# A change to a kernel

A Trainium2 kernel in raw Bass. Each change is traced through the code before it is run; then its result is given, and at the end why.

## The inputs

From the reference program:

~~~python
kernel_name = 'mk_adaln_d2_jaxref_r8_61f287'
~~~

The reference program's inputs, by name, type and shape:

~~~text
L0_attn_hidden_states: float32 [4, 256, 256]
L0_attn_Wz: float32 [256, 4096]
L0_attn_Wx: float32 [256, 4096]
L0_attn_WB: float32 [256, 1024]
L0_attn_WC: float32 [256, 1024]
L0_attn_Wdt: float32 [256, 64]
L0_attn_conv_w: float32 [6144, 4]
L0_attn_conv_b: float32 [6144]
L0_attn_dt_bias: float32 [64]
L0_attn_A_log: float32 [64]
L0_attn_D: float32 [64]
L0_attn_norm_w: float32 [4096]
L0_attn_Wout: float32 [4096, 256]
L0_ffn_gate_w: float32 [16, 256]
L0_ffn_w_gate: float32 [16, 256, 176]
L0_ffn_w_up: float32 [16, 256, 176]
L0_ffn_w_down: float32 [16, 176, 256]
L0_ffn_ws_gate: float32 [256, 352]
L0_ffn_ws_up: float32 [256, 352]
L0_ffn_ws_down: float32 [352, 256]
L0_c: float32 [4, 256]
L0_wmod: float32 [256, 1536]
L1_attn_Wq: float32 [256, 256]
L1_attn_Wk: float32 [256, 256]
L1_attn_Wv: float32 [256, 256]
L1_attn_Wo: float32 [256, 256]
L1_ffn_router_w: float32 [16, 256]
L1_ffn_router_bias: float32 [16]
L1_ffn_expert_gate_w: float32 [16, 128, 256]
L1_ffn_expert_up_w: float32 [16, 128, 256]
L1_ffn_expert_down_w: float32 [16, 256, 128]
L1_ffn_shared_gate_w: float32 [128, 256]
L1_ffn_shared_up_w: float32 [128, 256]
L1_ffn_shared_down_w: float32 [256, 128]
L1_c: float32 [4, 256]
L1_wmod: float32 [256, 1536]
~~~

## The kernel

This version passes the check below. Parts that the changes do not touch are left out, as marked.

~~~python
from contextlib import ExitStack
import concourse.bass as bass
from concourse import mybir
F32 = mybir.dt.float32
F32R = mybir.dt.float32r
U32 = mybir.dt.uint32
ALU = mybir.AluOpType
ACT = mybir.ActivationFunctionType
AX = mybir.AxisListType.X
P = 128
B, S, D = 4, 256, 256
NT = B * S // P
KD = D // P
HEADS, HD, GROUPS, NST = 64, 64, 8, 128
HG = HEADS // GROUPS
GC = HG * HD
XT = GC // P
# ... lines 18 to 21 left out
NIS = IS // IT
E1, F1, K1 = 16, 128, 4
AH, DH = 16, 16
EPS = 1e-5
CT = (INTER + 2 * GROUPS * NST) // P
# ... lines 27 to 34 stand in the diff
    with ExitStack() as ctx:
        def sb(name, shape, dt=F32):
            return ctx.enter_context(nc.sbuf_tensor(name, shape, dt))
        def sem(name):
            return ctx.enter_context(nc.semaphore(name))
        bank = [ctx.enter_context(nc.psum_tensor(f"bank{i}", [P, 512], F32)) for i in range(8)]
        const = sb("const", [P, C_ALL])
        ident = const[:, C_ID:C_ID + P]
        tri_gt = const[:, C_GT:C_GT + P]
        tri_le = const[:, C_LE:C_LE + P]
        ones = const[:, C_ONE:C_ONE + P]
# ... lines 46 to 48 left out
        iota = const[:, C_IOTA:C_IOTA + P]
        rope = const[:, C_ROPE:C_ALL].rearrange("p (s c d) -> p s c d", s=2, c=2)
        x = sb("x", [P, NT, D])
# ... lines 52 to 58 stand in the diff
        mv = sb("mv", [P, NT, 2])
        rstd = sb("rstd", [P, NT])
        std = sb("std", [P, NT])
        nmr = sb("nmr", [P, NT])
        y_acc = sb("y_acc", [P, NT, D])
# ... lines 64 to 68 left out
            def take(*shape, parts=P):
                n = 1
                for s in shape:
                    n *= s
                assert at[0] + n <= size, at[0] + n
                v = arena[0:parts, at[0]:at[0] + n]
                at[0] += n
                if len(shape) == 1:
                    return v
                names = "abcd"[:len(shape)]
                return v.rearrange("p (" + " ".join(names) + ") -> p " + " ".join(names),
                                   **{c: s for c, s in zip(names, shape)})
# ... lines 81 to 84 left out
        norm_h = sem("norm_h")
# ... lines 86 to 156 left out
        take = carver()
# ... lines 158 to 161 left out
        w_out = take(2, XT, D)
# ... lines 163 to 165 left out
        norm_w = cols[:, (TAPS + 1) * CT:(TAPS + 1) * CT + INTER // P]
        d_col = cols[:, COLS - 2 * KD * B - INTER // P:COLS - 2 * KD * B]
        c_t = cols[:, COLS - 2 * KD * B:COLS]
# ... lines 169 to 198 stand in the diff
        mrow = take_t(2, 6 * D, parts=B)
        wdt = take_t(KD, HEADS)
        tmp = [take_t(NT * HEADS) for _ in range(7)]
        dt_t = take_t(NT * P, parts=HEADS)
        conv_raw = take_t(P * TAPS, parts=CT)
        conv_w_raw = conv_raw.rearrange("t (p k) -> t k p", k=TAPS)
        conv_b_raw = take_t(P, parts=CT)
        norm_w_raw = take_t(P, parts=INTER // P)
        d_raw = take_t(HG // XT, parts=INTER // P)
# ... lines 208 to 219 stand in the diff
        parts = ((raw_x, w_x), (raw_b, w_b), (raw_c, w_c), (raw_z, w_z))
        def load_group(eng, g):
            for raw, nm, n in ((raw_x, "L0_attn_Wx", GC), (raw_b, "L0_attn_WB", NST), (raw_c, "L0_attn_WC", NST),
                               (raw_z, "L0_attn_Wz", GC)):
                eng.dma_start(raw, A[nm][:, g * n:(g + 1) * n].rearrange("(k p) n -> p k n", p=P)).then_inc(ld_a, 16)
# ... lines 225 to 230 stand in the diff
                nc.scalar.copy(w[:, g % 2, 0], raw).then_inc(act_whi, 1)
        def split_lo(pool, g):
            for i_, (raw, w) in enumerate(parts):
                pool.wait_ge(act_whi, NW * g + i_ + 1)
                nc.gpsimd.tensor_tensor(w[:, g % 2, 1], raw, w[:, g % 2, 0].bitcast(F32),
                                        ALU.subtract).then_inc(pool_wlo, 1)
        mod_bank = (bank[2], bank[3], bank[7])
        dt_bank = (bank[4], bank[6])
        def mod_final(dve, layer):
# ... lines 240 to 243 left out
            nc.vector.tensor_scalar(row[:, D:2 * D], b0[0:B, D:2 * D], 1.0, None, ALU.add).then_inc(mod_chain, 1)
# ... lines 245 to 258 left out
        with nc.Block() as block:
            @block.sync
            def _(sp):
# ... lines 262 to 267 left out
                sp.dma_start(const[:, :], A["const"]).then_inc(ld_const, 16)
                sp.dma_start(wmod[:, 0], A["L0_wmod"].rearrange("(k p) n -> p k n", p=P)).then_inc(ld_mod, 16)
                sp.dma_start(x[:, :, :], x_in).then_inc(ld_x, 16)
                sp.dma_start(wmod[:, 1], A["L1_wmod"].rearrange("(k p) n -> p k n", p=P)).then_inc(ld_mod1, 16)
                sp.dma_start(wdt, A["L0_attn_Wdt"].rearrange("(k p) n -> p k n", p=P)).then_inc(ld_row, 16)
                sp.dma_start(a_log, A["L0_attn_A_log"].partition_broadcast(P)).then_inc(ld_row, 16)
                sp.dma_start(dt_bias, A["L0_attn_dt_bias"].partition_broadcast(P)).then_inc(ld_row, 16)
# ... lines 275 to 277 left out
                for layer in range(2):
                    sp.wait_ge(mod_chain, MC * (layer + 1))
                    sp.dma_start(rows[layer], mrow[:, layer]).then_inc(st_mod, 16)
                    if layer == 0:
                        sp.wait_ge(st_mod, 16)
# ... lines 283 to 288 stand in the diff
                nc.scalar.copy(cols, bank[6][:, 0:COLS]).then_inc(act_cols, 1)
                act.wait_ge(act_cols, 1)
                nc.scalar.activation(cs[:, :], c_t, ACT.Silu).then_inc(act_cs, 1)
                norm_act(act, 0)
                act.wait_ge(ld_row, 48)
                nc.scalar.copy(wdt_r[:, 0], wdt).then_inc(act_wdt, 1)
                norm_act_copy(act, 0, bank[0:2])
                for th in range(2):
                    act.wait_ge(pe_dt, th + 1)
                    nc.scalar.copy(dt_t[:, th * 512:(th + 1) * 512], dt_bank[th][0:HEADS, :]).then_inc(act_wdt, 1)
                act.wait_ge(dve_alog, 1)
                nc.scalar.activation(a_log, a_log, ACT.Exp).then_inc(act_exp, 1)
# ... lines 301 to 312 stand in the diff
                pe.wait_ge(ld_conv, 96)
                for k in range(TAPS):
                    nc.tensor.transpose(bank[6][:, k * CT:(k + 1) * CT], conv_w_raw[:, k, :], ident[0:CT, 0:CT])
                nc.tensor.transpose(bank[6][:, TAPS * CT:(TAPS + 1) * CT], conv_b_raw, ident[0:CT, 0:CT])
# ... lines 317 to 319 left out
                pe.wait_ge(dve_dw, 1)
# ... lines 321 to 325 left out
                last.then_inc(pe_cols, 1)
                pe.wait_ge(ld_mod, 16)
# ... lines 328 to 340 left out
                pe.wait_ge(dve_wdt, 1)
                for th in range(2):
                    pe.wait_ge(norm_hT, NT // 4 * (th + 1))
                    tok = slice(th * 512, (th + 1) * 512)
                    for k in range(KD):
                        last = mm3(dt_bank[th][0:HEADS, :], (wdt_r[:, 0, k, :], wdt_r[:, 1, k, :]),
                                   (hT_hi[:, k, tok], hT_lo[:, k, tok]), k == 0, k == KD - 1)
                    last.then_inc(pe_dt, 1)
                pe.wait_ge(act_wdt, 3)
                for t in range(NT):
# ... lines 351 to 363 stand in the diff
                nc.vector.tensor_copy(d_wide.rearrange("t (a d) -> t a d", d=HD),
# ... lines 365 to 371 stand in the diff
                dve.wait_ge(ld_x, 16)
                for t in range(NT):
                    norm_stats(0, t)
                norm_dve(dve, 0)
                dve.wait_ge(act_wdt, 1)
                nc.vector.tensor_tensor(wdt_r[:, 1], wdt, wdt_r[:, 0].bitcast(F32), ALU.subtract).then_inc(dve_wdt, 1)
                norm_dve_lo(dve, 0, bank[0:2])
                mod_final(dve, 1)
                dve.wait_ge(pe_dt, 3)
                v3 = [t_.rearrange("p (t n) -> p t n", t=NT) for t_ in tmp]
                nc.vector.tensor_tensor(v3[0], bank[5][:, :].rearrange("p (t n) -> p t n", t=NT),
                                        bc(dt_bias.unsqueeze(1), [P, NT, HEADS]), ALU.add).then_inc(dt_chain, 1)
                dve.wait_ge(dt_chain, 1)
                nc.vector.scalar_tensor_tensor(out=tmp[1], in0=tmp[0], scalar=-1.0, in1=tmp[0],
                                               op0=ALU.mult, op1=ALU.min).then_inc(dt_chain, 1)
# ... lines 387 to 393 left out
                dve.wait_ge(dt_chain, 6)
                nc.vector.tensor_tensor(tmp[5], tmp[4], tmp[4], ALU.mult).then_inc(dt_chain, 1)
                dve.wait_ge(dt_chain, 7)
                nc.vector.tensor_scalar(tmp[6], tmp[5], 1.0 / 13, None, ALU.mult).then_inc(dt_chain, 1)
                n = 8
                for odd in (11, 9, 7, 5, 3):
                    dve.wait_ge(dt_chain, n)
                    nc.vector.scalar_tensor_tensor(out=tmp[6], in0=tmp[6], scalar=1.0 / odd, in1=tmp[5],
                                                   op0=ALU.add, op1=ALU.mult).then_inc(dt_chain, 1)
                    n += 1
                dve.wait_ge(dt_chain, n)
                nc.vector.scalar_tensor_tensor(out=tmp[6], in0=tmp[6], scalar=1.0, in1=tmp[4],
                                               op0=ALU.add, op1=ALU.mult).then_inc(dt_chain, 1)
                dve.wait_ge(dt_chain, n + 1)
                dtf = dt.rearrange("p t n -> p (t n)")
# ... lines 409 to 436 stand in the diff
            return proj[(5 * i + k) % 2]
        def tiles(ap):
            return ap.rearrange("p (m t) -> p m t", m=XT)
# ... lines 440 to 451 stand in the diff
                    g, b = i // B, i % B
                    if b == 0 and k_ == 0:
                        pe.wait_ge(pool_wlo, NW * (g + 1))
                    if k_ < 2:
                        if i:
                            pe.wait_ge(act_sg, 2 * (i - 1) + k_ + 1)
                    else:
                        pe.wait_ge(dve_conv, 3 * i + k_ - 1)
                    tok = slice(b * S, (b + 1) * S)
                    for half in range(2):
                        m = 2 * k_ + half if k_ < 3 else 2 * (k_ - 3) + half
                        w_ = (w_x if m < XT else w_b if m == XT else w_c) if k_ < 3 else w_z
                        w = w_[:, g % 2, :, :, m * P:(m + 1) * P] if m < XT else w_[:, g % 2]
                        for k in range(KD):
                            last = mm3(pair_of(i, k_)[:, half * S:(half + 1) * S], (w[:, 0, k, :], w[:, 1, k, :]),
# ... lines 467 to 510 stand in the diff
                    for c in range(2):
                        last = nc.tensor.matmul(TB[:, 3 * P + c:3 * P + c + 1], sq[:, 0, c * P:(c + 1) * P],
                                                ones[:, 0:1], start=True, stop=True)
                    last.then_inc(pe_out, 1)
                for k_ in range(5):
                    project(0, k_)
                for i in range(STEPS):
                    more = i + 1 < STEPS
                    v = xc[:, i % 2]
                    if more:
                        project(i + 1, 0)
# ... lines 522 to 529 stand in the diff
                    if i:
# ... lines 531 to 571 stand in the diff
                def tap(i, p_):
                    act.wait_ge(pe_conv, 3 * i + p_ + 1)
# ... lines 574 to 580 left out
                def silu(i, p_):
                    act.wait_ge(dve_conv, 3 * i + p_ + 1)
                    if i >= 2 and p_ == 0:
                        act.wait_ge(pe_xt, 2 * (i - 1))
                        act.wait_ge(dve_y, XT * (i - 1))
                    nc.scalar.activation(xc[:, i % 2, 2 * p_:2 * p_ + 2, :], acc[:, p_], ACT.Silu).then_inc(act_xc, 1)
                def gate(i, k):
                    act.wait_ge(pe_gate, 2 * i + k + 1)
                    if i >= 2:
# ... lines 590 to 615 stand in the diff
                gate(0, 0)
                gate(0, 1)
                for i in range(STEPS):
                    more = i + 1 < STEPS
                    if more:
                        tap(i + 1, 0)
# ... lines 622 to 682 stand in the diff
                    pool.wait_ge(act_sq, i + 1)
# ... lines 684 to 699 stand in the diff
                        pool.wait_ge(ld_o[g % 2], 16 * (g // 2 + 1))
                        nc.gpsimd.tensor_tensor(w_out[:, g % 2], w_out[:, g % 2],
                                                bc(norm_w[:, XT * g:XT * (g + 1)].unsqueeze(2), [P, XT, D]),
# ... lines 703 to 711 stand in the diff
            def _(dve):
                def conv_rest(i, p_):
                    n0 = 6 * (3 * i + p_)
                    dve.wait_ge(act_tap, 6 * i + 2 * p_ + 2)
                    for j in range(6):
# ... lines 717 to 720 left out
                        nc.vector.scalar_tensor_tensor(
                            out=acc[:, p_, m % 2, sh:], in0=pair_of(i, p_)[:, (m % 2) * S:(m % 2 + 1) * S - sh],
                            scalar=conv_w[:, ct, TAPS - 1 - sh:TAPS - sh], in1=acc[:, p_, m % 2, sh:],
# ... lines 724 to 750 stand in the diff
                    nc.vector.tensor_copy(ss[:, 2 * b:2 * b + 2, i // B], TB[:, 3 * P:3 * P + 2]).then_inc(dve_out, 1)
                    if i >= B:
                        dve.wait_ge(dve_out, 2 * (i - B) + 2)
                    ya = y_acc[:, 2 * b:2 * b + 2, :]
                    nc.vector.tensor_tensor(ya, OB[:, :].rearrange("p (c d) -> p c d", c=2), ya,
                                            ALU.add).then_inc(dve_out, 1)
                for p_ in range(3):
                    conv_rest(0, p_)
# ... lines 759 to 787 stand in the diff
        wu = take(2, 4, KD, I0)
        wd = take(2, 4, 2, D, parts=IT)
        wsg = take(KD, IS)
        wsu = take(KD, IS)
        wsd = take(NIS, D, parts=IT)
# ... lines 793 to 806 left out
        takeh = carver(halves, HALVES)
        slot = takeh(NT, 4, P)
# ... lines 809 to 816 left out
        cum = take(NT - 1, E0)
# ... lines 818 to 825 left out
        NQ = E0 // 4
# ... lines 827 to 845 left out
        with nc.Block() as block:
            @block.sync
            def _(sp):
# ... lines 849 to 853 left out
                for eq in range(NQ):
# ... lines 855 to 861 left out
                    e4, r_ = slice(4 * eq, 4 * eq + 4), eq % 2
# ... lines 863 to 866 left out
            def _(pe):
# ... lines 868 to 874 left out
                def shared_up(u):
                    th, j = u // NIS, u % NIS
# ... lines 877 to 1079 left out
            def _(dve):
# ... lines 1081 to 1162 left out
                for eq in range(NQ):
                    more = eq + 1 < NQ
# ... lines 1165 to 1177 left out
                    for t in range(NT):
# ... lines 1179 to 1182 left out
                        if eq:
                            dve.wait_ge(dve_y, u - NT + 1)
                        nc.vector.tensor_tensor(y_acc[:, t, :], bank[6 + t % 2][:, 0:D], y_acc[:, t, :],
                                                ALU.add).then_inc(dve_y, 1)
        take = carver()
        w_raw = take(4, 2, D)
        prob_sb = take(4, 512)
        takeh = carver(halves, HALVES)
        w_t = takeh(3, 2, KD, D)
        w_o = takeh(2, 4, D)
# ... lines 1193 to 1200 stand in the diff
        prob_t = w_raw.rearrange("p a b c -> p a (b c)")
        mx = take(4, 4)
        nmx = take(4, 4)
        rs = take(NT, AH)
        rrs = take(NT, AH)
        otmp = take(D)
        W1 = 3 * D
# ... lines 1208 to 1212 left out
        def load_experts(eng, e0, e1):
            e = slice(e0, e1)
            eng.dma_start(w1_raw[:, e, 0, :], A["L1_ffn_expert_gate_w"][e].rearrange("e f h -> f e h")).then_inc(ld_w1, 16)
# ... lines 1216 to 1230 left out
        with nc.Block() as block:
# ... lines 1232 to 1245 left out
            def _(pe):
# ... lines 1247 to 1338 left out
                def project(t):
                    pe.wait_ge(dve_at, t + 1)
                    if t:
                        pe.wait_ge(dve_o, t)
                    for j in range(4):
                        last = mm3(bank[7][:, 0:D], (att_t[:, 0, j, :], att_t[:, 1, j, :]),
                                   (w_o[:, 0, j, :], w_o[:, 1, j, :]), j == 0, j == 3)
                    last.then_inc(pe_wo, 1)
# ... lines 1347 to 1374 left out
            def _(act):
# ... lines 1376 to 1395 left out
                def exps(u):
                    b, qt, js = units[u]
                    nk = P * (qt + 1)
                    for r in range(4):
                        act.wait_ge(dve_nm, 4 * u + r + 1)
                        if u:
                            act.wait_ge(pe_pt, 4 * (u - 1) + r + 1)
                        for i_, j in enumerate(js):
                            hd = 4 * j + r
                            last = nc.scalar.activation(prob_sb[:, r, i_ * nk:(i_ + 1) * nk], bank[r][:, i_ * nk:(i_ + 1) * nk],
                                                        ACT.Exp, bias=nmx[:, r, i_:i_ + 1], scale=DH ** -0.5,
                                                        accum_out=rs[:, 2 * b + qt, hd:hd + 1])
                        last.then_inc(act_p, 1)
# ... lines 1409 to 1426 left out
            def _(dve):
# ... lines 1428 to 1465 left out
                def reciprocal(u, r):
                    b, qt, js = units[u]
                    dve.wait_ge(act_p, 4 * u + r + 1)
                    def heads(ap):
# ... lines 1470 to 1524 left out
        take = carver()
# ... lines 1526 to 1528 left out
        takeh = carver(halves, HALVES)
# ... lines 1530 to 1547 left out
        with nc.Block() as block:
# ... lines 1549 to 1684 left out
            def _(dve):
# ... lines 1686 to 1698 left out
                def product(u):
                    th = u % 2
# ... lines 1701 to 1704 left out
                def sums(u):
                    n, th = u // 2, u % 2
# ... lines 1707 to 1778 left out
def kernel(**inputs):
# ... lines 1780 to 1790 left out
    aps["const"] = nc.dram_tensor("const_in", arrays["const_in"].shape, F32, kind="ExternalInput").ap()
# ... lines 1792 to 1796 left out
~~~

## The check

Each version is built for the chip and then run in the instruction-level simulator with its race detector on. The run must end, and the outputs must be finite and agree with the reference within bounds. A version can fail by a data race, a semaphore race, a deadlock, NaN or inf, wrong values, a read of memory that it has not written, or a refusal by the build. The simulator fills memory that was never written with NaN and refuses most reads of bytes that still belong to an earlier tile.

## Change 1, to the kernel above

~~~diff
--- before.py
+++ after.py
@@ -27,8 +27,11 @@
 COLS = (TAPS + 1) * CT + 2 * (INTER // P) + 2 * KD * B
 C_ID, C_GT, C_LE, C_ONE, C_LE2, C_LT, C_NEG, C_IOTA, C_ROPE = [P * i for i in range(9)]
 C_ALL = C_ROPE + 2 * 2 * DH
-ARENA = 23610
-HALVES = 14340
+ARENA = 23270
+HALVES = 15360
+LA_MIN = -112.0
+GRID = 49152.0
+CR = 36
 def bc(ap, shape):
     return ap.broadcast_to(shape)
 def build(nc, A, out):
@@ -52,7 +55,6 @@
         h = sb("h", [P, NT, D])
         hT_hi = sb("hT_hi", [P, KD, NT * P], F32R)
         hT_lo = sb("hT_lo", [P, KD, NT * P], F32R)
-        tri_gt_r = sb("tri_gt_r", [P, P], F32R)
         cs = sb("cs", [P, 2 * KD * B])
         mod = sb("mod", [P, B, 3 * D])
         stats = sb("stats", [P, NT, 6])
@@ -169,30 +171,27 @@
         a_log = take(HEADS)
         dt_bias = take(HEADS)
         dt = take(NT, HEADS)
-        la = take(2, NT, HEADS)
-        dte = take(B, HEADS)
-        ef = take(2, B, HEADS)
         base = take(1).offset % ARENA
         xc = take(2, 6, S)
         acc = take(3, 2, S)
-        ebuf = take(2, 4, P)
-        mbuf = take(2, 4, 4, P)
+        mbuf = take(3, 3, 4 * P)
         xtok = take(2, GC)
         xd = take(2, GC)
-        xe = take(GC)
         gm = take(2, 3 * P)
         gt = take(2, XT, S)
-        ef_wide = take(GC)
+        cum_a = take(NT * P)
+        cum_b = take(NT * P)
         sg = h[:, :, :].rearrange("p (i m) d -> p i m d", i=2)
         sq = mod[:, :, 0:S]
-        ef_t = mod[:, :, S:S + P]
-        off = mod[:, :, S + P:S + 2 * P]
         takeh = carver(halves, HALVES)
         w_x = takeh(2, 2, KD, GC)
         w_b = takeh(2, 2, KD, NST)
         w_c = takeh(2, 2, KD, NST)
         w_z = takeh(2, 2, KD, GC)
-        rbuf = takeh(2, 4, 4, P)
+        c_space = takeh(2, HG, S)
+        c_rows = c_space[0:CR]
+        c_cols = takeh(2, 2, S)[0:CR]
+        wdt_r = c_space[:, 0, 0, :].rearrange("p (s k n) -> p s k n", s=2, k=KD)
         take_t = carver()
         take_t(base)
         wmod = take_t(2, KD, 6 * D)
@@ -208,12 +207,19 @@
         d_wide = take_t(P, parts=INTER // P)
         c_raw = take_t(2, D, parts=B)
         mscr = take_t(2, D, parts=B)
-        la_r = sb("la_r", [P, NT, HEADS], F32R)
-        wdt_r = rbuf[:, 0, 0, :].rearrange("p s (k n) -> p s k n", k=KD)
-        (ld_x, ld_const, ld_mod, ld_row, ld_conv, act_cs, dt_chain, act_exp, pe_dt, pe_ef, act_ef,
-         dve_setup, pe_cols, act_cols, dve_alog, act_wdt, dve_wdt, ld_a, act_whi, pool_wlo, dve_dw) = (
-            sem(n) for n in "ld_x ld_const ld_mod ld_row ld_conv act_cs dt_chain act_exp pe_dt pe_ef act_ef "
-            "dve_setup pe_cols act_cols dve_alog act_wdt dve_wdt ld_a act_whi pool_wlo dve_dw".split())
+        la = take_t(NT, HEADS)
+        lac = take_t(NT, 2, HEADS)
+        pick = take_t(HG + 2, parts=CR)
+        (ld_x, ld_const, ld_mod, ld_row, ld_conv, act_cs, dt_chain, act_exp, pe_dt, pe_cum, act_cum,
+         dve_setup, pe_cols, act_cols, dve_alog, act_wdt, dve_wdt, ld_a, act_whi, pool_wlo, dve_dw, dve_pick,
+         pool_c, dve_cum) = (
+            sem(n) for n in "ld_x ld_const ld_mod ld_row ld_conv act_cs dt_chain act_exp pe_dt pe_cum act_cum "
+            "dve_setup pe_cols act_cols dve_alog act_wdt dve_wdt ld_a act_whi pool_wlo dve_dw dve_pick pool_c "
+            "dve_cum".split())
+        st_cum = sem("st_cum")
+        cum_rows = nc.dram_tensor("cum_rows", (4, HEADS, B * S), F32, kind="Internal").ap()
+        ld_c = [sem("ld_c_even"), sem("ld_c_odd")]
+        LC = 16 * 5
         x_in = A["L0_attn_hidden_states"].rearrange("b (c p) d -> p (b c) d", p=P)
         ld_o = [sem("ld_o_even"), sem("ld_o_odd")]
         NW = 4
@@ -225,6 +231,12 @@
         def load_out(eng, g):
             eng.dma_start(w_out[:, g % 2], A["L0_attn_Wout"][g * GC:(g + 1) * GC, :]
                           .rearrange("(k p) n -> p k n", p=P)).then_inc(ld_o[g % 2], 16)
+        def load_decay(eng, i):
+            g, b, r = i // B, i % B, i % 2
+            src = cum_rows[:, g * HG:(g + 1) * HG, b * S:(b + 1) * S]
+            eng.dma_start(c_rows[32:CR, r].bitcast(F32), src).then_inc(ld_c[r], 16)
+            for n in range(4):
+                eng.dma_start(c_cols[n * HG:(n + 1) * HG, r, n // 2, :].bitcast(F32), src[n]).then_inc(ld_c[r], 16)
         def split_hi(act, g):
             act.wait_ge(ld_a, 16 * NW * (g + 1))
             for raw, w in parts:
@@ -283,6 +295,16 @@
                         load_shift_scale(sp, 0)
                         load_gate(sp, 0)
                 sp.wait_ge(st_mod, 32)
+                sp.wait_ge(pool_c, 6)
+                sp.wait_ge(act_cum, 2)
+                for s_ in range(2):
+                    sp.dma_start(cum_rows[2 * s_], cum_a[s_ * HEADS:(s_ + 1) * HEADS, :]).then_inc(st_cum, 16)
+                sp.wait_ge(dve_cum, 2)
+                for s_ in range(2):
+                    sp.dma_start(cum_rows[2 * s_ + 1], cum_b[s_ * HEADS:(s_ + 1) * HEADS, :]).then_inc(st_cum, 16)
+                sp.wait_ge(st_cum, 64)
+                load_decay(sp, 0)
+                load_decay(sp, 1)
             @block.scalar
             def _(act):
                 act.wait_ge(pe_cols, 1)
@@ -301,12 +323,21 @@
                 act.wait_ge(dt_chain, 2)
                 nc.scalar.activation(tmp[1], tmp[1], ACT.Exp).then_inc(act_exp, 1)
                 split_hi(act, 0)
-                act.wait_ge(pe_ef, 1)
-                nc.scalar.activation(ef.rearrange("p a b h -> p (a b h)"), bank[4][:, :], ACT.Exp).then_inc(act_ef, 1)
+                for th in range(2):
+                    act.wait_ge(pe_cum, th + 1)
+                    nc.scalar.copy(cum_a[:, th * 512:(th + 1) * 512].bitcast(F32R), dt_bank[th][:, :]).then_inc(act_cum, 1)
             @block.gpsimd
             def _(pool):
                 norm_pool(pool, 0)
                 split_lo(pool, 0)
+                pool.wait_ge(dve_pick, 3)
+                pool.wait_ge(pe_dt, 2)
+                for i in range(2):
+                    nc.gpsimd.tensor_scalar(c_rows[:, i], bc(pick[:, 0:HG].unsqueeze(2), [CR, HG, S]), -1.0, None,
+                                            ALU.mult).then_inc(pool_c, 1)
+                    for s_ in range(2):
+                        nc.gpsimd.tensor_copy(c_cols[:, i, s_],
+                                              bc(pick[:, HG + s_:HG + s_ + 1], [CR, S])).then_inc(pool_c, 1)
             @block.tensor
             def _(pe):
                 pe.wait_ge(ld_const, 16)
@@ -351,13 +382,15 @@
                     last = nc.tensor.transpose(bank[5][:, t * HEADS:(t + 1) * HEADS], dt_t[:, t * P:(t + 1) * P],
                                                ident[0:HEADS, 0:HEADS])
                 last.then_inc(pe_dt, 1)
-                pe.wait_ge(dve_setup, 1)
+                pe.wait_ge(dve_setup, 3)
                 for b in range(B):
-                    nc.tensor.matmul(bank[4][:, b * HEADS:(b + 1) * HEADS], tri_gt, la[:, 0, 2 * b, :],
-                                     start=True, stop=True)
-                    last = nc.tensor.matmul(bank[4][:, (B + b) * HEADS:(B + b + 1) * HEADS], tri_le,
-                                            la[:, 0, 2 * b + 1, :], start=True, stop=True)
-                last.then_inc(pe_ef, 1)
+                    cum = dt_bank[b // 2][:, b % 2 * S:(b % 2 + 1) * S]
+                    early_, late_ = (lac[:, 2 * b + c].rearrange("p s h -> p (s h)") for c in range(2))
+                    nc.tensor.matmul(cum[:, 0:P], early_, tri_le, start=True, stop=True)
+                    nc.tensor.matmul(cum[:, P:S], late_, tri_le, start=True, stop=False)
+                    last = nc.tensor.matmul(cum[:, P:S], early_, ones, start=False, stop=True)
+                    if b % 2:
+                        last.then_inc(pe_cum, 1)
             @block.vector
             def _(dve):
                 dve.wait_ge(ld_conv, 96)
@@ -365,7 +398,11 @@
                                       bc(d_raw.unsqueeze(2), [INTER // P, HG // XT, HD])).then_inc(dve_dw, 1)
                 nc.vector.memset(y_acc[:, :, :], 0.0)
                 dve.wait_ge(ld_const, 16)
-                nc.vector.tensor_copy(tri_gt_r[:, :], tri_gt)
+                nc.vector.tensor_reduce(pick[:, 0:HG], ident[0:CR, 0:4 * HG].rearrange("p (a h) -> p h a", h=HG),
+                                        AX, ALU.add).then_inc(dve_pick, 1)
+                for s_ in range(2):
+                    nc.vector.tensor_tensor(pick[:, HG + s_:HG + s_ + 1], ident[0:CR, 32 + 2 * s_:33 + 2 * s_],
+                                            ident[0:CR, 33 + 2 * s_:34 + 2 * s_], ALU.add).then_inc(dve_pick, 1)
                 dve.wait_ge(ld_row, 48)
                 nc.vector.tensor_scalar(a_log, a_log, 88.0, None, ALU.min).then_inc(dve_alog, 1)
                 mod_final(dve, 0)
@@ -409,28 +446,30 @@
                 nc.vector.scalar_tensor_tensor(out=dtf, in0=tmp[6], scalar=2.0, in1=tmp[2],
                                                op0=ALU.mult, op1=ALU.add).then_inc(dt_chain, 1)
                 dve.wait_ge(dt_chain, n + 2)
-                nc.vector.tensor_tensor(la[:, 0], dt, bc(a_log.unsqueeze(1), [P, NT, HEADS]), ALU.mult).then_inc(dt_chain, 1)
+                nc.vector.tensor_tensor(la, dt, bc(a_log.unsqueeze(1), [P, NT, HEADS]), ALU.mult).then_inc(dt_chain, 1)
                 dve.wait_ge(dt_chain, n + 3)
-                nc.vector.tensor_scalar(la[:, 0], la[:, 0], -1.0, -1.0e4, ALU.mult, ALU.max).then_inc(dve_setup, 1)
+                nc.vector.tensor_scalar(la, la, -1.0, LA_MIN, ALU.mult, ALU.max).then_inc(dt_chain, 1)
+                dve.wait_ge(dt_chain, n + 4)
+                nc.vector.tensor_scalar(lac[:, :, 1], la, GRID, None, ALU.add).then_inc(dve_setup, 1)
                 dve.wait_ge(dve_setup, 1)
-                nc.vector.tensor_copy(la_r[:, :, :], la[:, 0]).then_inc(dve_setup, 1)
+                nc.vector.tensor_scalar(lac[:, :, 0], lac[:, :, 1], -GRID, None, ALU.add).then_inc(dve_setup, 1)
                 dve.wait_ge(dve_setup, 2)
-                nc.vector.tensor_tensor(la[:, 1], la[:, 0], la_r[:, :, :].bitcast(F32), ALU.subtract).then_inc(dve_setup, 1)
-                dve.wait_ge(act_ef, 1)
-                nc.vector.tensor_tensor(dte, ef[:, 0], dt.rearrange("p (b c) n -> p b c n", c=2)[:, :, 0, :],
-                                        ALU.mult).then_inc(dve_setup, 1)
+                nc.vector.tensor_tensor(lac[:, :, 1], la, lac[:, :, 0], ALU.subtract).then_inc(dve_setup, 1)
+                for th in range(2):
+                    dve.wait_ge(act_cum, th + 1)
+                    nc.vector.tensor_tensor(cum_b[:, th * 512:(th + 1) * 512].bitcast(F32R), dt_bank[th][:, :],
+                                            cum_a[:, th * 512:(th + 1) * 512],
+                                            ALU.subtract).then_inc(dve_cum, 1)
         names = ("pe_conv act_tap dve_chain dve_conv act_xc pe_gate act_sg pe_g dve_gm pe_xt act_xt pool_xd "
-                 "pool_xe pool_r pe_l act_e dve_m pe_y dve_y pe_off dve_off dve_g pool_g pe_ef act_ef act_efw act_sq pool_sq "
-                 "pe_out dve_out pool_w").split()
+                 "pe_l act_e dve_m pe_y dve_y pool_g act_sq pool_sq pe_out dve_out pool_w").split()
         q = {n: sem("m_" + n) for n in names}
         (pe_conv, act_tap, dve_chain, dve_conv, act_xc, pe_gate, act_sg, pe_g, dve_gm, pe_xt, act_xt, pool_xd,
-         pool_xe, pool_r, pe_l, act_e, dve_m, pe_y, dve_y, pe_off, dve_off, dve_g, pool_g, pe_eft, act_eft, act_efw, act_sq, pool_sq,
-         pe_out, dve_out, pool_w) = (q[n] for n in names)
+         pe_l, act_e, dve_m, pe_y, dve_y, pool_g, act_sq, pool_sq, pe_out, dve_out, pool_w) = (q[n] for n in names)
         P0, P1, W0, W1, TB, Y0, Y1, OB = bank
         STEPS = GROUPS * B
         proj = (P0, P1)
         work = (W0, W1)
-        FIRST_L = 3
+        LU = 6
         def conv_tile(g, m):
             return XT * g + m if m < XT else (32 + g if m == XT else 40 + g)
         def pair_of(i, k):
@@ -440,12 +479,16 @@
         with nc.Block() as block:
             @block.sync
             def _(sp):
-                for g in range(1, GROUPS):
-                    sp.wait_ge(pool_wlo, NW * g)
-                    load_group(sp, g)
-                    if g >= 2:
-                        sp.wait_ge(pe_out, B * (g - 1))
-                        load_out(sp, g)
+                for i in range(2, STEPS):
+                    g = i // B
+                    if i == 2 or (i % B == B - 1 and 0 < g < GROUPS - 1):
+                        sp.wait_ge(pool_wlo, NW * (g + 1))
+                        load_group(sp, g + 1)
+                    sp.wait_ge(pe_l, LU * (i - 1))
+                    load_decay(sp, i)
+                    if i % B == B - 1 and 0 < g < GROUPS - 1:
+                        sp.wait_ge(pe_out, B * g)
+                        load_out(sp, g + 1)
             @block.tensor
             def _(pe):
                 def project(i, k_):
@@ -467,44 +510,57 @@
                                        (hT_hi[:, k, tok], hT_lo[:, k, tok]), k == 0, k == KD - 1)
                     last.then_inc(pe_conv if k_ < 3 else pe_gate, 1)
                 def x_rows(i, c):
-                    if i and c == 0:
-                        pe.wait_ge(act_e, 4 * i)
-                    if i and c == 1:
-                        pe.wait_ge(dve_off, i)
+                    if i:
+                        pe.wait_ge(dve_m, LU * i - 1 + c)
                     for m in range(XT):
                         last = nc.tensor.transpose(work[c][:, m * P:(m + 1) * P], xc[:, i % 2, m, c * P:(c + 1) * P],
                                                    ident)
                     last.then_inc(pe_xt, 1)
-                def half_decay(i):
-                    pe.wait_ge(act_xt, 2 * i + 1)
-                    pe.wait_ge(act_efw, i + 1)
-                    for m in range(XT):
-                        last = nc.tensor.transpose(W0[:, m * P:(m + 1) * P], ef_wide[:, m * P:(m + 1) * P], ident)
-                    last.then_inc(pe_eft, 1)
-                def decays(u):
-                    i, k = u // 4, u % 4
-                    pe.wait_ge(pool_r, u + 1)
-                    if k == 0:
-                        pe.wait_ge(act_xt, 2 * i + 2)
-                    elif k == 1:
-                        pe.wait_ge(act_eft, i + 1)
+                def decays(i, u):
+                    if u == 0:
+                        pe.wait_ge(ld_c[i % 2], LC * (i // 2 + 1))
+                    if u < 2:
+                        pe.wait_ge(act_xt, 2 * i + u + 1)
                     else:
-                        pe.wait_ge(act_e, u - 1)
+                        pe.wait_ge(dve_m, LU * i + u - 1)
+                    hq, kb = u // 3, u % 3 // 2
+                    to = work[u % 2][:, :]
+                    if kb:
+                        heads = c_rows[:, i % 2, 4 * hq:4 * hq + 4, P:S]
+                        to = to.rearrange("p (h t) -> p h t", h=4)
+                    else:
+                        h0 = 4 * hq + 2 * (u % 3)
+                        heads = c_rows[:, i % 2, h0:h0 + 2, :].rearrange("p h t -> p (h t)")
                     for s_ in range(2):
-                        last = nc.tensor.matmul(work[(FIRST_L + k) % 2][:, :], tri_gt_r[:, :],
-                                                rbuf[:, s_, u % 4].rearrange("p a b -> p (a b)"),
+                        last = nc.tensor.matmul(to, c_cols[:, i % 2, s_, kb * P:(kb + 1) * P], heads,
                                                 start=s_ == 0, stop=s_ == 1)
                     last.then_inc(pe_l, 1)
-                def out_proj(i):
+                def scan(i, hq):
+                    pe.wait_ge(dve_m, LU * i + 3 * hq + 3)
+                    pe.wait_ge(pool_xd, 2 * i + 2)
+                    if i:
+                        pe.wait_ge(dve_y, XT * (i - 1) + 2 * hq + 2)
+                    slot = (2 * i + hq) % 3
+                    for mm in range(2):
+                        for kb in range(2):
+                            for a in range(2):
+                                hh, r0 = 4 * hq + 2 * mm + a, HD * a
+                                m_ = (mbuf[:, slot, mm, a * S:(a + 1) * S] if kb == 0 else
+                                      mbuf[:, slot, 2, (2 * mm + a) * P:(2 * mm + a + 1) * P])
+                                last = nc.tensor.matmul((Y0, Y1)[hq][r0:r0 + HD, mm * S + kb * P:(mm + 1) * S],
+                                                        xd[:, kb, hh * HD:(hh + 1) * HD], m_,
+                                                        start=kb == 0, stop=kb == 1)
+                    last.then_inc(pe_y, 1)
+                def out_proj(i, c):
                     g = i // B
-                    if i:
-                        pe.wait_ge(dve_out, 2 * i)
-                    pe.wait_ge(pool_w, g + 1)
-                    pe.wait_ge(pool_g, i + 1)
-                    for c in range(2):
-                        for m in range(XT):
-                            nc.tensor.matmul(OB[:, c * D:(c + 1) * D], gt[:, i % 2, m, c * P:(c + 1) * P],
-                                             w_out[:, g % 2, m, :], start=m == 0, stop=m == XT - 1)
+                    if c == 0:
+                        if i:
+                            pe.wait_ge(dve_out, 2 * i)
+                        pe.wait_ge(pool_w, g + 1)
+                        pe.wait_ge(pool_g, i + 1)
+                    for m in range(XT):
+                        nc.tensor.matmul(OB[:, c * D:(c + 1) * D], gt[:, i % 2, m, c * P:(c + 1) * P],
+                                         w_out[:, g % 2, m, :], start=m == 0, stop=m == XT - 1)
                 def square_rows(i):
                     pe.wait_ge(pool_sq, 2 * (i + 1))
                     pe.wait_ge(dve_gm, min(i + 2, STEPS))
@@ -522,8 +578,6 @@
                     pe.wait_ge(act_xc, 3 * i + 2)
                     x_rows(i, 0)
                     x_rows(i, 1)
-                    if more:
-                        project(i + 1, 1)
                     pe.wait_ge(act_xc, 3 * (i + 1))
                     if i >= 2:
                         pe.wait_ge(dve_out, 2 * (i - 1))
@@ -531,41 +585,30 @@
                         pe.wait_ge(dve_gm, i)
                     nc.tensor.matmul(TB[:, 0:S], v[:, 4, 0:P], v[:, 5, :], start=True, stop=True)
                     nc.tensor.matmul(TB[:, S:S + P], v[:, 4, P:S], v[:, 5, P:S], start=True, stop=True).then_inc(pe_g, 1)
-                    half_decay(i)
-                    decays(4 * i)
-                    decays(4 * i + 1)
+                    decays(i, 0)
+                    decays(i, 1)
+                    if more:
+                        project(i + 1, 1)
+                    decays(i, 2)
+                    decays(i, 3)
                     if more:
                         project(i + 1, 2)
-                    decays(4 * i + 2)
-                    decays(4 * i + 3)
                     if i:
-                        out_proj(i - 1)
+                        out_proj(i - 1, 0)
+                    decays(i, 4)
                     if more:
                         project(i + 1, 3)
-                    pe.wait_ge(pool_xe, i + 1)
-                    pe.wait_ge(act_e, 4 * i + 3)
-                    pe.wait_ge(dve_gm, i + 1)
-                    for m in range(XT):
-                        last = nc.tensor.matmul(W1[:, m * P:(m + 1) * P], xe[:, m * P:(m + 1) * P],
-                                                gm[:, i % 2, P:2 * P], start=True, stop=True)
-                    last.then_inc(pe_off, 1)
+                    scan(i, 0)
+                    decays(i, 5)
+                    if i:
+                        out_proj(i - 1, 1)
                     if more:
                         project(i + 1, 4)
-                    if i:
-                        pe.wait_ge(dve_y, XT * i)
-                    for c in range(2):
-                        pe.wait_ge(dve_m, 4 * i + 2 * c + 2)
-                        pe.wait_ge(pool_xd, 2 * i + c + 1)
-                        for hh in range(HG):
-                            m, r0 = hh // 2, HD * (hh % 2)
-                            last = nc.tensor.matmul((Y0, Y1)[m // 2][r0:r0 + HD,
-                                                                     m % 2 * S + c * P:m % 2 * S + (c + 1) * P],
-                                                    xd[:, c, hh * HD:(hh + 1) * HD],
-                                                    mbuf[:, i % 2, 2 * c + hh // 4, hh % 4, :], start=True, stop=True)
-                        last.then_inc(pe_y, 1)
+                    scan(i, 1)
                     if i:
                         square_rows(i - 1)
-                out_proj(STEPS - 1)
+                out_proj(STEPS - 1, 0)
+                out_proj(STEPS - 1, 1)
                 square_rows(STEPS - 1)
             @block.scalar
             def _(act):
@@ -590,26 +633,14 @@
                         act.wait_ge(pool_g, i - 1)
                     nc.scalar.activation(sg[:, i % 2, 2 * k:2 * k + 2, :].rearrange("p m t -> p (m t)"),
                                          pair_of(i, 3 + k)[:, :], ACT.Silu).then_inc(act_sg, 1)
-                def exps(u):
-                    k = u % 4
-                    act.wait_ge(pe_l, u + 1)
-                    if u >= 2:
-                        act.wait_ge(dve_m, u - 1)
-                    nc.scalar.activation(ebuf[:, u % 2].rearrange("p a b -> p (a b)"), work[(FIRST_L + k) % 2][:, :],
-                                         ACT.Exp).then_inc(act_e, 1)
+                def exps(i, u):
+                    act.wait_ge(pe_l, LU * i + u + 1)
+                    nc.scalar.activation(work[u % 2][:, :], work[u % 2][:, :], ACT.Exp).then_inc(act_e, 1)
                 def squares(i):
                     act.wait_ge(pool_g, i + 1)
                     if i:
                         act.wait_ge(pe_out, i)
                     nc.scalar.activation(sq, gt[:, i % 2], ACT.Square).then_inc(act_sq, 1)
-                def widen(i):
-                    g, b = i // B, i % B
-                    if i:
-                        act.wait_ge(pe_eft, i)
-                    nc.scalar.copy(ef_wide.rearrange("p (h d) -> p h d", d=HD),
-                                   bc(ef[:, 1, b, g * HG:(g + 1) * HG].unsqueeze(2),
-                                      [P, HG, HD])).then_inc(act_efw, 1)
-                widen(0)
                 for p_ in range(3):
                     tap(0, p_)
                     silu(0, p_)
@@ -622,61 +653,44 @@
                     for c in range(2):
                         act.wait_ge(pe_xt, 2 * i + c + 1)
                         if i:
-                            act.wait_ge(pool_xd, 2 * i)
-                            act.wait_ge(pool_xe, i)
+                            act.wait_ge(pool_xd, 2 * (i - 1) + c + 1)
                         nc.scalar.copy(xtok[:, c], work[c][:, :]).then_inc(act_xt, 1)
-                    act.wait_ge(pe_eft, i + 1)
-                    if i:
-                        act.wait_ge(dve_off, i)
-                    nc.scalar.copy(ef_t, tiles(W0[:, :])).then_inc(act_eft, 1)
-                    exps(4 * i)
-                    exps(4 * i + 1)
+                    exps(i, 0)
+                    exps(i, 1)
                     if more:
                         tap(i + 1, 1)
+                    exps(i, 2)
+                    exps(i, 3)
+                    if more:
                         tap(i + 1, 2)
+                    exps(i, 4)
                     if i:
                         squares(i - 1)
-                    exps(4 * i + 2)
-                    exps(4 * i + 3)
+                    exps(i, 5)
                     if more:
                         silu(i + 1, 0)
                         silu(i + 1, 1)
                         gate(i + 1, 0)
                         silu(i + 1, 2)
                         gate(i + 1, 1)
-                        widen(i + 1)
                     if i % B == 0 and i // B + 1 < GROUPS:
                         split_hi(act, i // B + 1)
                 squares(STEPS - 1)
             @block.gpsimd
             def _(pool):
-                def decay_rows(u):
-                    i, c, hf = u // 4, u // 2 % 2, u % 2
-                    t, h0 = 2 * (i % B) + c, i // B * HG + 4 * hf
-                    if u >= 4:
-                        pool.wait_ge(pe_l, u - 3)
-                    for s_, a in ((0, la_r[:, t, h0:h0 + 4].bitcast(F32)), (1, la[:, 1, t, h0:h0 + 4])):
-                        last = nc.gpsimd.tensor_tensor(rbuf[:, s_, u % 4], bc(tri_le.unsqueeze(1), [P, 4, P]),
-                                                       bc(a.unsqueeze(2), [P, 4, P]), ALU.mult)
-                    last.then_inc(pool_r, 1)
                 def scaled(i):
                     g, b = i // B, i % B
                     hs = slice(g * HG, (g + 1) * HG)
-                    def times(dst, c, a):
-                        return nc.gpsimd.tensor_tensor(dst.rearrange("p (h d) -> p h d", d=HD),
-                                                       xtok[:, c].rearrange("p (h d) -> p h d", d=HD),
-                                                       bc(a.unsqueeze(2), [P, HG, HD]), ALU.mult)
                     for c in range(2):
                         pool.wait_ge(act_xt, 2 * i + c + 1)
                         if i:
-                            pool.wait_ge(pe_y, 2 * (i - 1) + c + 1)
-                        times(xd[:, c], c, dt[:, 2 * b + c, hs]).then_inc(pool_xd, 1)
-                        if c == 0:
-                            if i:
-                                pool.wait_ge(pe_off, i)
-                            times(xe, 0, dte[:, b, hs]).then_inc(pool_xe, 1)
+                            pool.wait_ge(pe_y, 2 * i)
+                        nc.gpsimd.tensor_tensor(xd[:, c].rearrange("p (h d) -> p h d", d=HD),
+                                                xtok[:, c].rearrange("p (h d) -> p h d", d=HD),
+                                                bc(dt[:, 2 * b + c, hs].unsqueeze(2), [P, HG, HD]),
+                                                ALU.mult).then_inc(pool_xd, 1)
                 def gated(i):
-                    pool.wait_ge(dve_g, i + 1)
+                    pool.wait_ge(dve_y, XT * (i + 1))
                     pool.wait_ge(act_sg, 2 * i + 2)
                     nc.gpsimd.tensor_tensor(gt[:, i % 2], gt[:, i % 2], sg[:, i % 2], ALU.mult).then_inc(pool_g, 1)
                 def square_sum(i):
@@ -684,16 +698,11 @@
                     nc.gpsimd.tensor_tensor(sq[:, 0:2], sq[:, 0:2], sq[:, 2:4], ALU.add).then_inc(pool_sq, 1)
                     pool.wait_ge(pool_sq, 2 * i + 1)
                     nc.gpsimd.tensor_tensor(sq[:, 0], sq[:, 0], sq[:, 1], ALU.add).then_inc(pool_sq, 1)
-                for u in range(4):
-                    decay_rows(u)
                 for i in range(STEPS):
                     g = i // B
                     if i:
                         gated(i - 1)
                     scaled(i)
-                    if i + 1 < STEPS:
-                        decay_rows(4 * i + 4)
-                        decay_rows(4 * i + 5)
                     if i:
                         square_sum(i - 1)
                     if i % B == 0:
@@ -703,9 +712,6 @@
                                                 ALU.mult).then_inc(pool_w, 1)
                     if i % B == 1 and g + 1 < GROUPS:
                         split_lo(pool, g + 1)
-                    if i + 1 < STEPS:
-                        decay_rows(4 * i + 6)
-                        decay_rows(4 * i + 7)
                 gated(STEPS - 1)
                 square_sum(STEPS - 1)
             @block.vector
@@ -724,27 +730,27 @@
                             op0=ALU.mult, op1=ALU.add).then_inc(dve_chain, 1)
                     dve.wait_ge(dve_chain, n0 + 6)
                     nc.vector.engine_nop().then_inc(dve_conv, 1)
-                def masked(u):
-                    i, c = u // 4, u // 2 % 2
-                    dve.wait_ge(act_e, u + 1)
-                    if i >= 2:
-                        dve.wait_ge(pe_y, 2 * (i - 2) + c + 1)
-                    nc.vector.tensor_tensor(mbuf[:, i % 2, u % 4], ebuf[:, u % 2],
-                                            bc(gm[:, i % 2, 2 * c * P:(2 * c + 1) * P].unsqueeze(1), [P, 4, P]),
-                                            ALU.mult).then_inc(dve_m, 1)
-                def scan_out(i):
-                    dve.wait_ge(pe_y, 2 * i + 2)
+                def masked(i, u):
+                    slot, hq, kb = (2 * i + u // 3) % 3, u // 3, u % 3 // 2
+                    dve.wait_ge(act_e, LU * i + u + 1)
+                    if 2 * i + hq >= 3:
+                        dve.wait_ge(pe_y, 2 * i + hq - 2)
+                    n, t, g0 = (4, P, S) if kb else (2, S, 0)
+                    nc.vector.scalar_tensor_tensor(
+                        out=mbuf[:, slot, u % 3].rearrange("p (h t) -> p h t", h=n),
+                        in0=work[u % 2][:, :].rearrange("p (h t) -> p h t", h=n), scalar=2.0,
+                        in1=bc(gm[:, i % 2, g0:g0 + t].unsqueeze(1), [P, n, t]), op0=ALU.min,
+                        op1=ALU.mult).then_inc(dve_m, 1)
+                def scan_out(i, hq):
+                    dve.wait_ge(pe_y, 2 * i + hq + 1)
                     if i >= 2:
                         dve.wait_ge(pe_out, i - 1)
-                    for m in range(XT):
+                    for m in range(2 * hq, 2 * hq + 2):
                         ct = XT * (i // B) + m
                         nc.vector.scalar_tensor_tensor(
                             out=gt[:, i % 2, m, :], in0=xc[:, i % 2, m, :], scalar=d_col[:, ct:ct + 1],
-                            in1=(Y0, Y1)[m // 2][:, (m % 2) * S:(m % 2 + 1) * S], op0=ALU.mult,
+                            in1=(Y0, Y1)[hq][:, (m % 2) * S:(m % 2 + 1) * S], op0=ALU.mult,
                             op1=ALU.add).then_inc(dve_y, 1)
-                    dve.wait_ge(dve_y, XT * (i + 1))
-                    dve.wait_ge(dve_off, i + 1)
-                    nc.vector.tensor_tensor(gt[:, i % 2, :, P:S], gt[:, i % 2, :, P:S], off, ALU.add).then_inc(dve_g, 1)
                 def out_sum(i):
                     b = i % B
                     dve.wait_ge(pe_out, i + 1)
@@ -759,29 +765,26 @@
                 for i in range(STEPS):
                     more = i + 1 < STEPS
                     if i:
-                        scan_out(i - 1)
+                        scan_out(i - 1, 1)
                     if more:
                         conv_rest(i + 1, 0)
                     dve.wait_ge(pe_g, i + 1)
-                    if i >= 2:
-                        dve.wait_ge(pe_off, i - 1)
                     nc.vector.tensor_tensor(gm[:, i % 2], TB[:, 0:3 * P], causal3, ALU.mult).then_inc(dve_gm, 1)
                     dve.wait_ge(dve_gm, i + 1)
-                    masked(4 * i)
-                    masked(4 * i + 1)
+                    masked(i, 0)
+                    masked(i, 1)
                     if more:
                         conv_rest(i + 1, 1)
+                    masked(i, 2)
+                    masked(i, 3)
+                    if more:
                         conv_rest(i + 1, 2)
-                    masked(4 * i + 2)
-                    masked(4 * i + 3)
-                    dve.wait_ge(pe_off, i + 1)
-                    dve.wait_ge(act_eft, i + 1)
-                    if i:
-                        dve.wait_ge(dve_g, i)
-                    nc.vector.tensor_tensor(off, tiles(W1[:, :]), ef_t, ALU.mult).then_inc(dve_off, 1)
+                    masked(i, 4)
+                    scan_out(i, 0)
+                    masked(i, 5)
                     if i:
                         out_sum(i - 1)
-                scan_out(STEPS - 1)
+                scan_out(STEPS - 1, 1)
                 out_sum(STEPS - 1)
         take = carver()
         wg = take(2, 4, KD, I0)
@@ -1193,8 +1196,7 @@
         att_t = takeh(2, 4, P)
         wo_pad = take(2, AH, 32)
         qkp = take(2, 2, AH, 32)
-        r_a = take(2 * AH, DH)
-        r_b = take(2 * AH, DH)
+        r_a, r_b = (prob_sb[:, i].rearrange("p (h d) -> p h d", d=DH) for i in range(2))
         q_t = take(4, NT * P)
         k_t = take(4, NT * P)
         v_sb = take(NT, AH, 32)
~~~

### Trace

1. Hunks in order.
- Constants: `ARENA` 23610→23270, `HALVES` 14340→15360, new `LA_MIN`, `GRID`, `CR`.
- `tri_gt_r` is removed.
- Carving: `la`, `dte`, `ef`, `ebuf`, `xe`, `ef_wide`, `rbuf` go. `mbuf` becomes three slots; `cum_a`, `cum_b`, `c_space`, `c_cols` arrive; `wdt_r` moves.
- Setup: `lac`, `pick`, DRAM `cum_rows`, `load_decay`, `pool_c`, `act_cum`, `dve_cum`, `st_cum`, `ld_c`.
- Setup engines: cumulative sums go into banks 4 and 6, then to DRAM and back.
- Main loop: six decay units per step in W0/W1, Exp in place, `min 2` times `gm`, and a `scan` accumulating over key blocks. `off`, `xe` and `efw` paths go.
- SP loop: loads per step.
- Later phase: `r_a`, `r_b` alias `prob_sb`.

2. Space. Halves: 4096+1024+1024+4096 = 10240, plus 4096 for `c_space` and 1024 for `c_cols`, gives 15360, exactly `HALVES`. Above `base`, `take` uses 1+3072+1536+4608+1024+1024+768+2048+1024+1024 = 16129. With TAPS 4, `take_t` ends at 14722 after `d_raw`, then `d_wide` 14850, `c_raw` 15362, `mscr` 15874, `la` 16386, `lac` 17410, `pick` 17420. `base` follows from partly hidden lines: raws 2560, `w_out` 2048, `cols` 320, `a_log`, `dt_bias`, `dt` 640, so about 5568, total 22988 < 23270.
SBUF in bytes: arena 93080, halves 61440, x/h/y_acc 24576, hT 16384, mod 12288, const 4352, small ones 416, together 212536. The Trainium skill's SBUF page gives about 208 KiB usable. Growth over the passing code is 160 bytes. It fits unless the unseen lines hold more than about 300 bytes.

3. Does `cum_b` overwrite live data? It spans 15105–16129 and `la` starts at 15874. The last reader of `la` raises `dve_setup` to 3; PE waits `dve_setup` 3, ACT waits `pe_cum`, and DVE waits `act_cum` before writing `cum_b`. `cum_a` lies over `conv_raw` and `c_raw`, used before that chain. `lac` and `pick` lie above 16129.

4. Mathematics of the decay matrix. `pick[p,h]` is 1 for p%8==h and p<32; `pick[:,8+s]` is 1 at rows 32+2s and 33+2s. Pool writes `c_rows` as −pick, then DMA fills rows 32..35 with the four cum parts. `c_cols[.., s]` has rows 0..31 zero and ones at its two rows, then DMA fills n*8.. in plane n//2. For s=0 the product is −(parts 0,1 at key)+(parts 0,1 at t); s=1 adds parts 2,3. The sum is cum_t−cum_k. The part numbers agree: `cum_rows[2*s_]` is from `cum_a`, `[2*s_+1]` from `cum_b`, and rows s*64+h follow `p (s h)`.

5. Precision. 49152+la has a spacing of 2^-8, so the coarse part is a multiple of 1/256; 256·112·256 ≈ 2^22.8 stays exact. F32R copy plus F32R remainder keep both halves. The late block is `late_`·tri_le plus `early_`·ones, as a prefix sum needs.

6. Setup ordering. `wdt_r` shares `c_space[:,0,0]`; Pool waits `pe_dt` 2, after its last matmul. SP waits `pool_c` 6 before loading over Pool's writes, and `st_cum` 64 covers four DMAs before DRAM is read. Bank 4/6 rewrites follow PE's `act_wdt` 3. DVE reads bank `th` after ACT's copy of it, so no two engines share a bank.

7. W0/W1. `decays(0,0)` waits `act_xt` 1 and `decays(0,1)` waits 2. `decays(i,2)` waits `dve_m` 6i+1, which is `masked(i,0)`; u=5 waits 6i+4, `masked(i,3)`. `exps` follows `pe_l`, `masked` follows `act_e`. `x_rows(i,0)` waits 6i−1, `masked(i-1,4)`, the last W0 reader; c=1 waits 6i. The Exp writes fp32 to PSUM, which ACT may do; DVE takes one PSUM tensor and one SBUF tensor.

8. `mbuf`. With j=2i+hq, the slot is j%3 and reuse waits `pe_y` j−2, meaning scan j−3 is done. Trip 31: j=62,63, waits 60,61. `scan` reads `[slot, mm, a*S..]` for head 4hq+2mm+a, as `masked` u%3=mm wrote it, and plane 2 for key block 1. In PSUM, kb=0 starts 256 columns; kb=1 adds to the last 128 before `mm`=1 starts again. The a=1 start covers partitions 64..127 only, and zero regions are per quadrant, so the a=0 bits survive. No matmul with `stop` writes the first 128 columns; the PSUM page says last_mm has no effect on hardware.

9. Other reuse. `xd` waits `pe_y` 2i, both scans of i−1. `xtok[:,c]` waits `pool_xd` 2(i−1)+c+1. Y banks: `dve_y` 4(i−1)+2hq+2 is `scan_out(i-1,hq)`. `gt` waits `pe_out` i−1, raised after both halves of `out_proj(i-2)`. `gated` waits `dve_y` 4(i+1). `silu(i+1,0)` waits `dve_y` 4i, which reaches the old reads of `xc`.

10. SP and `ld_c`. i=2 waits `pe_l` 6 (step 0's decays) and refills slot 0; the next wait is 80·2. Step 31 waits 80·16 on the odd semaphore, with loads 1,3,…,31, sixteen of them. Only one load per parity is in flight. Groups load at i=2,7,11,…,27 as 1,2,…,7. Can ACT block at step 4 on `split_hi` 2? SP reaches iteration 7 after `pe_l` 30, which step 4's decays meet without that weight, then it loads. No cycle. `load_out(2)` at i=7 waits `pe_out` 4, reached at the end of PE step 4.

11. Cycle within a step. PE: decays 0,1, project 1, decays 2,3, project 2, out half, decay 4, project 3, scan 0, decay 5, out half, project 4, scan 1. `project(i+1,2)` needs `conv_rest(i+1,0)`, before `masked(i,0)`. `project 3` needs `conv_rest 1`, placed before `masked 2`. `project 4` needs `conv_rest 2`, after `masked 3`; its taps come after `exps 3`. `scan_out(i,0)` before `masked 5` needs scan 0, whose needs are `dve_m` 6i+3 and `pool_xd` 2i+2. `squares(i-1)` needs `pool_g` i, from `scan_out(i-1,1)` at the head of DVE's step. Every wait points backward.

12. Infinity. Above the diagonal cum_t−cum_k is positive and can pass 88, so Exp may give +inf in PSUM. `op0=ALU.min` with 2.0 comes before the product with `gm`, so inf becomes 2 and then 0 times 2 is 0. Only an intermediate test that refuses inf itself would object; the printed lines do not show one.

13. `r_a`, `r_b` over `prob_sb[:,0:2]`: `exps` waits `dve_nm`. Whether every rope use precedes the first `exps` lies in left-out lines. The saved 1024 columns fit the smaller arena. The DMA writes `c_rows` through `bitcast(F32)` with data already rounded as F32R, so there is no cast.

14. Weighing. No certain fault is found. The riskiest new access is the in-place Exp that may overflow, closed by `min` 2.0; next is the unseen rope alias. The forecast is a pass, with inf on the way and the alias race as the residual risks.

Verdict before the run: it passes the check (chance of passing: 67 in 100).

### Result

The version produced NaN or inf.

~~~text
NonfiniteError: dt.float32@bank2_set:[[512, 128], [1, 512]]_acted has 8128 nonfinite elements, 12.40234375%
~~~

## Trying a fix

Step 12 found this overflow but trusted the later `ALU.min`. `bank2` is `W0`; its 8128 elements are 128·127/2, one head's strict triangle at adjacent decays above 88. The exponent needs its bound before `ACT.Exp` writes. ScalarE can supply it in place, for all six units.

~~~diff
--- before.py
+++ after.py
@@ -471,4 +471,5 @@
         work = (W0, W1)
         LU = 6
+        act_lim = sem("act_lim")
         def conv_tile(g, m):
             return XT * g + m if m < XT else (32 + g if m == XT else 40 + g)
@@ -636,5 +637,7 @@
                 def exps(i, u):
                     act.wait_ge(pe_l, LU * i + u + 1)
-                    nc.scalar.activation(work[u % 2][:, :], work[u % 2][:, :], ACT.Exp).then_inc(act_e, 1)
+                    nc.scalar.activation(work[u % 2][:, :], work[u % 2][:, :], ACT.Relu, scale=-1.0).then_inc(act_lim, 1)
+                    act.wait_ge(act_lim, LU * i + u + 1)
+                    nc.scalar.activation(work[u % 2][:, :], work[u % 2][:, :], ACT.Exp, scale=-1.0).then_inc(act_e, 1)
                 def squares(i):
                     act.wait_ge(pool_g, i + 1)
~~~

`Relu` of -x followed by `Exp` at scale -1 gives exp(min(x, 0)), never above 1, and leaves the causal entries alone. `act_lim` counts six per step and orders the two passes; `act_e` keeps its counts, and no memory is added beyond one semaphore, against several removed. Later faults that the first one may hide remain: the `r_a`/`r_b` alias over `prob_sb` and races in the new waits. Chance of passing: 80 in 100.

The patched version passed the check.

The run confirms that bounding the exponent before `ACT.Exp` clears the refusal; the alias and the waits that the forecast doubted passed too. The patched version was not run on a chip. The patch cures the overflow and keeps the whole change. It costs one more ScalarE pass and a wait on `act_lim` per unit. `op0=ALU.min` with 2.0 in `masked` is now redundant and could go.

## Why change 1 failed

Under this check a masked entry must here stay finite where `ACT.Exp` writes it, not only where it is used: the check lists "NaN or inf" as a failure, and the run shows that it applies to this activation's intermediate PSUM write. The kernel before the change needed no upper bound. Its decay units formed only sums over k < j ≤ t, from `tri_gt` against `tri_le` times the decays, and those are never positive.

On a chip, the `min` would likely turn inf into 2, and the zero of `gm` would remove it (not run).

The trace in hindsight. Step 12 went wrong. It saw that Exp "may give +inf in PSUM", then dismissed it with "Only an intermediate test that refuses inf itself would object; the printed lines do not show one." The check lists "NaN or inf" apart from its demand that the outputs be finite, so a test on intermediate writes should have been reckoned with. Step 14 kept inf as a residual risk but called the Exp "closed by `min` 2.0", which acts only after the ACT write.

The size was also left at "can pass 88". `LA_MIN = -112.0` admits a single step above the limit, and a sum of up to 127 steps passes it more easily, so overflow was to be expected wherever decay is strong.

The patched version passed with the space, `mbuf` slots and `ld_c` counts of steps 2, 8 and 10 unchanged, and with the rope alias of step 13 in place.

To carry over. When a change replaces a sum that is never positive by a difference of prefix sums, find how large the Exp input can grow over the entries that are masked later too, and keep it below overflow before the Exp write if the check refuses inf on the way.
